# Two chained attention layers in one hand-synchronised kernel: group norm, split-precision q/k projections, key-major softmax attention across five engines, output projections

A Trainium2 kernel in raw Bass, reviewed for correctness before it was run.

## The reference

~~~python
import numpy as np
import jax
import jax.numpy as jnp
def _softmax(x, axis=-1):
    return jax.nn.softmax(x, axis=axis)
def _gelu(x):
    return jax.nn.gelu(x, approximate=True)
def _silu(x):
    return jax.nn.silu(x)
def _sigmoid(x):
    return jax.nn.sigmoid(x)
def _layernorm(x, axis=-1, eps=1e-5):
    m = jnp.mean(x, axis=axis, keepdims=True)
    v = jnp.var(x, axis=axis, keepdims=True)
    return (x - m) / jnp.sqrt(v + eps)
def _scatter_add(tgt, idx, src, axis=0):
    return tgt.at[idx].add(src)
def _segment_sum(src, seg, n):
    return jax.ops.segment_sum(src, seg, n)
kernel_name = 'mk_conv_seq_d2_conv_nchw512_6e242d'
def setup_inputs(seed: int = 0):
    np.random.seed(seed)
    _w = jnp.asarray
    def _rec_inputs():
        import jax
        import jax.numpy as jnp
        _gk = jax.random.key(seed)
        x = -0.0006537 + 1.001 * jax.random.normal(jax.random.fold_in(_gk, 1), (2, 512, 48, 48), jnp.float32)
        return x
    x = _rec_inputs()
    def _L0_conv_setup():
        import jax, jax.numpy as jnp
        import numpy as np
        B, C, H, W = (2, 512, 48, 48)
        HEADS = 8
        GROUPS = 32
        EPS = 1e-05
        def _group_norm(x, w, b):
            b_, c_, h_, w_ = x.shape
            xg = x.reshape(b_, GROUPS, c_ // GROUPS, h_, w_)
            mean = xg.mean(axis=(2, 3, 4), keepdims=True)
            var = xg.var(axis=(2, 3, 4), keepdims=True)
            xn = ((xg - mean) * jax.lax.rsqrt(var + EPS)).reshape(b_, c_, h_, w_)
            return xn * w[None, :, None, None] + b[None, :, None, None]
        key = jax.random.key(seed)
        ks = jax.random.split(key, 5)
        return {'x': jax.random.normal(ks[0], (B, C, H, W), jnp.float32), 'gn_w': jnp.ones((C,), jnp.float32), 'gn_b': jnp.zeros((C,), jnp.float32), 'qkv_w': jax.random.normal(ks[1], (3 * C, C), jnp.float32) / np.float32(np.sqrt(C)), 'qkv_b': jax.random.normal(ks[2], (3 * C,), jnp.float32) * 0.01, 'proj_w': jax.random.normal(ks[3], (C, C), jnp.float32) / np.float32(np.sqrt(C)), 'proj_b': jax.random.normal(ks[4], (C,), jnp.float32) * 0.01}
    _L0_conv_all = _L0_conv_setup()
    _L0_conv_in = {k: v for k, v in _L0_conv_all.items() if k in ('gn_w', 'gn_b', 'qkv_w', 'qkv_b', 'proj_w', 'proj_b', )}
    del _L0_conv_all
    def _L1_conv_setup():
        import jax, jax.numpy as jnp
        import numpy as np
        FREQ_DIM = 32
        TIME_DIM = 32
        HEADS = 8
        TWO_PI = 6.283185307179586
        def get_embeddings(B, H, W, freq_dim, time_dim, dtype):
            nf = freq_dim // 2
            ln_x = jnp.log2(jnp.arange(0, H * nf, dtype=jnp.float32))
            ln_x = ln_x.at[0].set(-2.0)
            ln_x = ln_x.reshape(H, nf).T
            ln_x = ln_x * jnp.arange(1, nf + 1, dtype=jnp.float32)[:, None]
            freq = jnp.stack([jnp.cos(ln_x), jnp.sin(ln_x)], axis=1).reshape(freq_dim, H)
            freq = jnp.broadcast_to(freq[None, :, :, None], (B, freq_dim, H, W))
            nt = time_dim // 2
            k = jnp.arange(0, nt, dtype=jnp.float32) + 0.5
            x = jnp.arange(0, nt * W, dtype=jnp.float32).reshape(W, nt).T
            theta = k[:, None] * x / (W * nt) * TWO_PI
            time = jnp.stack([jnp.cos(theta), jnp.sin(theta)], axis=1).reshape(time_dim, W)
            time = jnp.broadcast_to(time[None, :, None, :], (B, time_dim, H, W))
            return jnp.concatenate([freq, time], axis=1).astype(dtype)
        key = jax.random.key(seed)
        ks = jax.random.split(key, 6)
        B, C, H, W = (2, 512, 64, 32)
        qkC = C + FREQ_DIM + TIME_DIM
        inner = HEADS * 64
        return {'hidden_states': jax.random.normal(ks[0], (B, C, H, W), dtype=jnp.float32), 'Wq': jax.random.normal(ks[1], (qkC, inner), dtype=jnp.float32) * 0.02, 'Wk': jax.random.normal(ks[2], (qkC, inner), dtype=jnp.float32) * 0.02, 'Wv': jax.random.normal(ks[3], (C, inner), dtype=jnp.float32) * 0.02, 'Wout': jax.random.normal(ks[4], (inner, C), dtype=jnp.float32) * 0.02, 'bout': jnp.zeros((C,), dtype=jnp.float32)}
    _L1_conv_all = _L1_conv_setup()
    _L1_conv_in = {k: v for k, v in _L1_conv_all.items() if k in ('Wq', 'Wk', 'Wv', 'Wout', 'bout', )}
    del _L1_conv_all
    return {
        "x": x,
        "L0_conv_gn_w": _L0_conv_in["gn_w"],
        "L0_conv_gn_b": _L0_conv_in["gn_b"],
        "L0_conv_qkv_w": _L0_conv_in["qkv_w"],
        "L0_conv_qkv_b": _L0_conv_in["qkv_b"],
        "L0_conv_proj_w": _L0_conv_in["proj_w"],
        "L0_conv_proj_b": _L0_conv_in["proj_b"],
        "L1_conv_Wq": _L1_conv_in["Wq"],
        "L1_conv_Wk": _L1_conv_in["Wk"],
        "L1_conv_Wv": _L1_conv_in["Wv"],
        "L1_conv_Wout": _L1_conv_in["Wout"],
        "L1_conv_bout": _L1_conv_in["bout"],
    }
def reference(x, L0_conv_gn_w, L0_conv_gn_b, L0_conv_qkv_w, L0_conv_qkv_b, L0_conv_proj_w, L0_conv_proj_b, L1_conv_Wq, L1_conv_Wk, L1_conv_Wv, L1_conv_Wout, L1_conv_bout):
    import jax
    import jax.numpy as jnp
    def _L0_conv_ref(x, gn_w, gn_b, qkv_w, qkv_b, proj_w, proj_b):
        import jax, jax.numpy as jnp
        import numpy as np
        B, C, H, W = (2, 512, 48, 48)
        HEADS = 8
        GROUPS = 32
        EPS = 1e-05
        def _group_norm(x, w, b):
            b_, c_, h_, w_ = x.shape
            xg = x.reshape(b_, GROUPS, c_ // GROUPS, h_, w_)
            mean = xg.mean(axis=(2, 3, 4), keepdims=True)
            var = xg.var(axis=(2, 3, 4), keepdims=True)
            xn = ((xg - mean) * jax.lax.rsqrt(var + EPS)).reshape(b_, c_, h_, w_)
            return xn * w[None, :, None, None] + b[None, :, None, None]
        bx, cx, hx, wx = x.shape
        d = cx // HEADS
        n = hx * wx
        xn = _group_norm(x, gn_w, gn_b)
        y = jnp.einsum('oc,bchw->bohw', qkv_w, xn) + qkv_b[None, :, None, None]
        qkv = y.reshape(bx * HEADS, d, 3, n)
        q, k, v = (qkv[:, :, 0, :], qkv[:, :, 1, :], qkv[:, :, 2, :])
        scale = np.float32(1.0 / np.sqrt(d))
        w_attn = jax.nn.softmax(jnp.einsum('ncq,nck->nqk', q, k * scale), axis=2)
        a = jnp.einsum('nqk,nck->ncq', w_attn, v).reshape(bx, cx, hx, wx)
        out = jnp.einsum('oc,bchw->bohw', proj_w, a) + proj_b[None, :, None, None]
        return out + x
    def _L1_conv_ref(hidden_states, Wq, Wk, Wv, Wout, bout):
        import jax, jax.numpy as jnp
        import numpy as np
        FREQ_DIM = 32
        TIME_DIM = 32
        HEADS = 8
        TWO_PI = 6.283185307179586
        def get_embeddings(B, H, W, freq_dim, time_dim, dtype):
            nf = freq_dim // 2
            ln_x = jnp.log2(jnp.arange(0, H * nf, dtype=jnp.float32))
            ln_x = ln_x.at[0].set(-2.0)
            ln_x = ln_x.reshape(H, nf).T
            ln_x = ln_x * jnp.arange(1, nf + 1, dtype=jnp.float32)[:, None]
            freq = jnp.stack([jnp.cos(ln_x), jnp.sin(ln_x)], axis=1).reshape(freq_dim, H)
            freq = jnp.broadcast_to(freq[None, :, :, None], (B, freq_dim, H, W))
            nt = time_dim // 2
            k = jnp.arange(0, nt, dtype=jnp.float32) + 0.5
            x = jnp.arange(0, nt * W, dtype=jnp.float32).reshape(W, nt).T
            theta = k[:, None] * x / (W * nt) * TWO_PI
            time = jnp.stack([jnp.cos(theta), jnp.sin(theta)], axis=1).reshape(time_dim, W)
            time = jnp.broadcast_to(time[None, :, None, :], (B, time_dim, H, W))
            return jnp.concatenate([freq, time], axis=1).astype(dtype)
        B, C, H, W = hidden_states.shape
        emb = get_embeddings(B, H, W, FREQ_DIM, TIME_DIM, hidden_states.dtype)
        qk_hs = jnp.concatenate([hidden_states, emb], axis=1)
        S = H * W
        qk_hs = qk_hs.reshape(B, -1, S).transpose(0, 2, 1)
        v_hs = hidden_states.reshape(B, C, S).transpose(0, 2, 1)
        q = qk_hs @ Wq
        k = qk_hs @ Wk
        v = v_hs @ Wv
        hd_qk = q.shape[-1] // HEADS
        hd_v = v.shape[-1] // HEADS
        q = q.reshape(B, S, HEADS, hd_qk).transpose(0, 2, 1, 3)
        k = k.reshape(B, S, HEADS, hd_qk).transpose(0, 2, 1, 3)
        v = v.reshape(B, S, HEADS, hd_v).transpose(0, 2, 1, 3)
        scale = 1.0 / jnp.sqrt(jnp.asarray(hd_qk, dtype=q.dtype))
        scores = jnp.einsum('bhqd,bhkd->bhqk', q, k) * scale
        attn = jax.nn.softmax(scores, axis=-1)
        o = jnp.einsum('bhqk,bhkd->bhqd', attn, v)
        o = o.transpose(0, 2, 1, 3).reshape(B, S, HEADS * hd_v)
        o = o @ Wout + bout
        o = o.transpose(0, 2, 1).reshape(B, C, H, W)
        return o + hidden_states
    def _gn(v, G=32, eps=1e-5):
        B_, C_, H_, W_ = v.shape
        g = v.reshape(B_, G, C_ // G, H_, W_)
        m = jnp.mean(g, axis=(2, 3, 4), keepdims=True)
        s = jnp.var(g, axis=(2, 3, 4), keepdims=True)
        return ((g - m) / jnp.sqrt(s + eps)).reshape(v.shape)
    def _ln_c(v, eps=1e-6):
        m = jnp.mean(v, axis=1, keepdims=True)
        s = jnp.var(v, axis=1, keepdims=True)
        return (v - m) / jnp.sqrt(s + eps)
    def _ln_t(v, eps=1e-5):
        m = jnp.mean(v, axis=-1, keepdims=True)
        s = jnp.var(v, axis=-1, keepdims=True)
        return (v - m) / jnp.sqrt(s + eps)
    def _to_tokens(v):
        B_, C_, H_, W_ = v.shape
        return v.reshape(B_, C_, H_ * W_).transpose(0, 2, 1)
    def _from_tokens(t, like):
        B_, C_, H_, W_ = like.shape
        return t.transpose(0, 2, 1).reshape(B_, C_, H_, W_)
    x = _L0_conv_ref(x, L0_conv_gn_w, L0_conv_gn_b, L0_conv_qkv_w, L0_conv_qkv_b, L0_conv_proj_w, L0_conv_proj_b)
    x = _L1_conv_ref(x, L1_conv_Wq, L1_conv_Wk, L1_conv_Wv, L1_conv_Wout, L1_conv_bout)
    return x
_drawn_inputs = setup_inputs
def setup_inputs(seed=0):
    import zlib
    import numpy as np
    out = dict(_drawn_inputs(seed))
    spreads = {'L0_conv_gn_w': (1.0, 0.6), 'L0_conv_gn_b': (0.0, 0.1), 'L1_conv_bout': (0.0, 0.1)}
    factors = {'L0_conv_qkv_b': 5.713, 'L0_conv_proj_b': 5.627, 'L1_conv_Wq': 8.0, 'L1_conv_Wk': 8.0}
    for name, (base, spread) in spreads.items():
        noise = np.random.default_rng([zlib.crc32(name.encode()), seed]).standard_normal(out[name].shape)
        drawn = base * np.exp(spread * noise) if base else spread * noise
        out[name] = jnp.asarray(drawn.astype(out[name].dtype))
    for name, factor in factors.items():
        out[name] = (out[name] * factor).astype(out[name].dtype)
    return out
~~~

## The kernel

A first version; none has passed the check yet.

The kernel computes both layers for a batch of 2 with 512 channels and 2304 tokens. Group norm and the projections write q, k and v to DRAM scratch, with q and k split into a rounded float32r high part and a low remainder. Attention walks 48 blocks of 384 queries with keys on the partitions. ScalarE copies scores out of PSUM and exponentiates, VectorE keeps running maxima, GpSimd reduces them over partitions, and the subtraction is shared between VectorE and GpSimd. TensorE accumulates P·V and the denominators while scores for later blocks run 17 slots ahead, and the output projection is fused with the next layer's q/k/v projection.

~~~python
from contextlib import ExitStack
import concourse.bass as bass
from concourse import mybir
F32 = mybir.dt.float32
F32R = mybir.dt.float32r
ALU = mybir.AluOpType
ACT = mybir.ActivationFunctionType
AX = mybir.AxisListType
P = 128
B, C, HW = 2, 512, 48 * 48
T = B * HW
CT = C // P
D = 64
PAIRS = C // (2 * D)
GROUP = C // 32
CH = 384
NCH = T // CH
TT = CH // P
KT = HW // P
JB = HW // CH
KC = KT // 3
SLOTS = 2 * KC
NB = B * PAIRS * JB
SCALE = float(D) ** -0.5
GN_EPS = 1e-5
EXP_LAG = 8
PV_LAG = SLOTS + 5
PV_TILES = [list(range(3 * v // 2, 3 * (v + 1) // 2)) for v in range(SLOTS)]
DEN_AT = SLOTS - KT // 2
LAST_USE = [max(max(v for v in range(SLOTS) if set(PV_TILES[v]) & {3 * c, 3 * c + 1, 3 * c + 2}),
                DEN_AT + (3 * c + 2) // 2) for c in range(KC)]
def sb_(ctx, nc, name, shape, dt=F32):
    return ctx.enter_context(nc.sbuf_tensor(name, shape, dt))
def group_norm_stage(nc, x_sb, par, gmat, x_d):
    with ExitStack() as ctx:
        st = sb_(ctx, nc, "gn_stats", [P, B * CT, JB, 6])
        mv = sb_(ctx, nc, "gn_mv", [P, B * CT, 2])
        dif = sb_(ctx, nc, "gn_dif", [P, B * CT])
        vv = sb_(ctx, nc, "gn_var", [P, B * CT])
        sd = sb_(ctx, nc, "gn_sd", [P, B * CT])
        rs = sb_(ctx, nc, "gn_rstd", [P, B * CT])
        tmp = sb_(ctx, nc, "gn_tmp", [P, B * CT])
        aa = sb_(ctx, nc, "gn_scale", [P, B * CT])
        bb = sb_(ctx, nc, "gn_shift", [P, B * CT])
        pm = ctx.enter_context(nc.psum_tensor("gn_mean", [P, 512], F32))
        pv = ctx.enter_context(nc.psum_tensor("gn_pvar", [P, 512], F32))
        x_in = [ctx.enter_context(nc.semaphore(f"x_in{n}")) for n in range(B * CT)]
        stats = ctx.enter_context(nc.semaphore("stats"))
        mean_mm = ctx.enter_context(nc.semaphore("mean_mm"))
        var_mm = ctx.enter_context(nc.semaphore("var_mm"))
        dev_done = ctx.enter_context(nc.semaphore("dev_done"))
        var_done = ctx.enter_context(nc.semaphore("var_done"))
        root_done = ctx.enter_context(nc.semaphore("root_done"))
        step = ctx.enter_context(nc.semaphore("gn_step"))
        block = ctx.enter_context(nc.Block())
        N = B * CT
        @block.sync
        def _(sp):
            for n in range(N):
                b, c = divmod(n, CT)
                sp.dma_start(x_sb[:, c, b * HW:(b + 1) * HW],
                             x_d[c * P:(c + 1) * P, b * HW:(b + 1) * HW]).then_inc(x_in[n], 16)
        @block.tensor
        def _(pe):
            pe.wait_ge(stats, N)
            nc.tensor.matmul(pm[:, 0:N], gmat[:, :], mv[:, :, 0], start=True, stop=True).then_inc(mean_mm, 1)
            pe.wait_ge(dev_done, 1)
            nc.tensor.matmul(pv[:, 0:N], gmat[:, :], vv[:, :], start=True, stop=True).then_inc(var_mm, 1)
        @block.scalar
        def _(act):
            act.wait_ge(var_done, 1)
            nc.scalar.activation(sd[:, :], vv[:, :], ACT.Sqrt).then_inc(root_done, 1)
        @block.vector
        def _(dve):
            done = [0]
            def then(ins):
                done[0] += 1
                ins.then_inc(step, 1)
                return done[0]
            for n in range(N):
                b, c = divmod(n, CT)
                dve.wait_ge(x_in[n], 16)
                for j in range(JB):
                    k = then(nc.vector.bn_stats(st[:, n, j, :], x_sb[:, c, b * HW + j * CH:b * HW + (j + 1) * CH]))
            dve.wait_ge(step, k)
            for n in range(N):
                nc.vector.bn_aggr(mv[:, n, :], st[:, n, :, :]).then_inc(stats, 1)
            dve.wait_ge(stats, N)
            dve.wait_ge(mean_mm, 1)
            k = then(nc.vector.tensor_tensor(dif[:, :], mv[:, :, 0], pm[:, 0:N], ALU.subtract))
            dve.wait_ge(step, k)
            k = then(nc.vector.tensor_tensor(tmp[:, :], dif[:, :], dif[:, :], ALU.mult))
            dve.wait_ge(step, k)
            nc.vector.tensor_tensor(vv[:, :], tmp[:, :], mv[:, :, 1], ALU.add).then_inc(dev_done, 1)
            dve.wait_ge(var_mm, 1)
            nc.vector.tensor_scalar(vv[:, :], pv[:, 0:N], GN_EPS, None, ALU.add).then_inc(var_done, 1)
            dve.wait_ge(root_done, 1)
            k = then(nc.vector.reciprocal(rs[:, :], sd[:, :]))
            dve.wait_ge(step, k)
            k = then(nc.vector.tensor_tensor(tmp[:, :], rs[:, :], rs[:, :], ALU.mult))
            dve.wait_ge(step, k)
            dve.wait_ge(var_done, 1)
            k = then(nc.vector.tensor_tensor(tmp[:, :], tmp[:, :], vv[:, :], ALU.mult))
            dve.wait_ge(step, k)
            k = then(nc.vector.tensor_scalar(tmp[:, :], tmp[:, :], -0.5, 1.5, ALU.mult, ALU.add))
            dve.wait_ge(step, k)
            k = then(nc.vector.tensor_tensor(rs[:, :], rs[:, :], tmp[:, :], ALU.mult))
            dve.wait_ge(step, k)
            for b in range(B):
                s = slice(b * CT, (b + 1) * CT)
                k = then(nc.vector.tensor_tensor(aa[:, s], rs[:, s], par["gn_w"], ALU.mult))
            dve.wait_ge(step, k)
            k = then(nc.vector.tensor_tensor(tmp[:, :], aa[:, :], pm[:, 0:N], ALU.mult))
            dve.wait_ge(step, k)
            for b in range(B):
                s = slice(b * CT, (b + 1) * CT)
                k = then(nc.vector.tensor_tensor(bb[:, s], par["gn_b"], tmp[:, s], ALU.subtract))
            dve.wait_ge(step, k)
            for n in range(N):
                b, c = divmod(n, CT)
                xs = x_sb[:, c, b * HW:(b + 1) * HW]
                nc.vector.tensor_scalar(xs, xs, aa[:, n:n + 1], bb[:, n:n + 1], ALU.mult, ALU.add)
def load_stage(nc, loads):
    with ExitStack() as ctx:
        loaded = ctx.enter_context(nc.semaphore("const_loaded"))
        block = ctx.enter_context(nc.Block())
        @block.sync
        def _(sp):
            for dst, src in loads:
                sp.dma_start(dst, src).then_inc(loaded, 16)
            sp.wait_ge(loaded, 16 * len(loads))
def chunk_stage(nc, name, psum, bufs, src=None, out_proj=None, qkv=None):
    with ExitStack() as ctx:
        def sem(n):
            return ctx.enter_context(nc.semaphore(f"{name}_{n}"))
        xc, att, res, hl, vo = bufs["xc"], bufs["att"], bufs["res"], bufs["hl"], bufs["vo"]
        att_in = [sem(f"att_in{p}") for p in range(2)]
        res_in = [sem(f"res_in{p}") for p in range(2)]
        xc_ready = sem("xc_ready")
        out_mm = sem("out_mm")
        qk_mm = sem("qk_mm")
        v_mm = sem("v_mm")
        high_done = sem("high_done")
        low_done = sem("low_done")
        v_done = sem("v_done")
        q_stored, k_stored = sem("q_stored"), sem("k_stored")
        v_stored = [sem(f"v_stored{p}") for p in range(2)]
        x_stored = [sem(f"x_stored{p}") for p in range(2)]
        block = ctx.enter_context(nc.Block())
        MT = 2 * CT
        XR = CT if out_proj else 1
        def qk_bank(m):
            return psum[:, m % 4, 0:CH]
        def v_bank(p, tt):
            return psum[:, 4 + (TT * p + tt) % 2, 0:C]
        def out_bank(m):
            return psum[:, 6 + m % 2, 0:CH]
        @block.sync
        def _(sp):
            with sp.Fori(0, NCH // 2) as it:
                for p in range(2):
                    i = 2 * it + p
                    tok = bass.ds(i * CH, CH)
                    if out_proj:
                        sp.wait_ge(out_mm, CT * (2 * it))
                        sp.dma_start(att[p][:, :, :], out_proj["att"].rearrange("(c p) t -> p c t", p=P)[:, :, tok])\
                            .then_inc(att_in[p], 16)
                        sp.wait_ge(xc_ready, XR * (2 * it))
                        sp.dma_start(res[p][:, :, :], out_proj["res"].rearrange("(c p) t -> p c t", p=P)[:, :, tok])\
                            .then_inc(res_in[p], 16)
                for p in range(2):
                    i = 2 * it + p
                    tok = bass.ds(i * CH, CH)
                    if out_proj:
                        sp.wait_ge(xc_ready, XR * (i + 1))
                        sp.dma_start(out_proj["dst"].rearrange("(c p) t -> p c t", p=P)[:, :, tok], xc[p][:, :, :])\
                            .then_inc(x_stored[p], 16)
                    if qkv:
                        for half, stored in ((0, q_stored), (1, k_stored)):
                            sp.wait_ge(low_done, MT * i + CT * (half + 1))
                            sp.dma_start(
                                qkv["qk"].rearrange("m w p t -> p (m w) t")[:, half * MT:(half + 1) * MT, tok],
                                hl[half].rearrange("p m w t -> p (m w) t")).then_inc(stored, 16)
                        sp.wait_ge(v_done, TT * (i + 1))
                        sp.dma_start(qkv["v"][bass.ds(i * CH, CH), :].rearrange("(a p) d -> p a d", p=P),
                                     vo[p][:, :, :]).then_inc(v_stored[p], 16)
            for p in range(2):
                if out_proj:
                    sp.wait_ge(x_stored[p], 16 * (NCH // 2))
                if qkv:
                    sp.wait_ge(v_stored[p], 16 * (NCH // 2))
            if qkv:
                sp.wait_ge(q_stored, 16 * NCH)
                sp.wait_ge(k_stored, 16 * NCH)
        @block.tensor
        def _(pe):
            with pe.Fori(0, NCH // 2) as it:
                for p in range(2):
                    i = 2 * it + p
                    if out_proj:
                        pe.wait_ge(att_in[p], 16 * (it + 1))
                        for m in range(CT):
                            if m >= 2:
                                pe.wait_ge(xc_ready, XR * i + m - 1)
                            for c in range(CT):
                                mm = nc.tensor.matmul(out_bank(m), out_proj["w"][:, c, m * P:(m + 1) * P],
                                                      att[p][:, c, :], start=(c == 0), stop=(c == CT - 1))
                            mm.then_inc(out_mm, 1)
                    pe.wait_ge(xc_ready, XR * (i + 1))
                    if not qkv:
                        continue
                    for m in range(MT):
                        if m >= 4:
                            pe.wait_ge(low_done, MT * i + m - 3)
                        elif m == 0:
                            pe.wait_ge(low_done, MT * i)
                        for c in range(CT):
                            mm = nc.tensor.matmul(qk_bank(m), qkv["w"][:, c, m * P:(m + 1) * P], xc[p][:, c, :],
                                                  start=(c == 0), stop=(c == CT - 1 and not qkv["emb"]))
                        if qkv["emb"]:
                            e = qkv["emb"]
                            mm = nc.tensor.matmul(qk_bank(m), e["w"][:, m * P:(m + 1) * P],
                                                  e["x"][:, bass.ds(i * CH, CH)], start=False, stop=True)
                        mm.then_inc(qk_mm, 1)
                    for tt in range(TT):
                        if tt >= 2:
                            pe.wait_ge(v_done, TT * i + tt - 1)
                        elif tt == 0:
                            pe.wait_ge(v_done, TT * i)
                        for c in range(CT):
                            mm = nc.tensor.matmul(v_bank(p, tt), xc[p][:, c, tt * P:(tt + 1) * P], qkv["wv"][:, c, :],
                                                  start=(c == 0), stop=(c == CT - 1))
                        mm.then_inc(v_mm, 1)
        @block.scalar
        def _(act):
            if not qkv:
                return
            with act.Fori(0, NCH // 2) as it:
                for p in range(2):
                    i = 2 * it + p
                    for m in range(MT):
                        half, mm = divmod(m, CT)
                        if mm == 0:
                            act.wait_ge((q_stored, k_stored)[half], 16 * i)
                        act.wait_ge(qk_mm, MT * i + m + 1)
                        high = hl[half][:, mm, 0, :].bitcast(F32R)
                        if qkv["bias"] is not None:
                            a = nc.scalar.activation(high, qk_bank(m), ACT.Identity, bias=qkv["bias"][:, m:m + 1])
                        else:
                            a = nc.scalar.activation(high, qk_bank(m), ACT.Copy)
                        a.then_inc(high_done, 1)
        @block.vector
        def _(dve):
            with dve.Fori(0, NCH // 2) as it:
                for p in range(2):
                    i = 2 * it + p
                    if out_proj:
                        dve.wait_ge(res_in[p], 16 * (it + 1))
                        dve.wait_ge(x_stored[p], 16 * it)
                        if qkv:
                            dve.wait_ge(v_mm, TT * (2 * it))
                        for m in range(CT):
                            dve.wait_ge(out_mm, CT * i + m + 1)
                            nc.vector.scalar_tensor_tensor(
                                out=xc[p][:, m, :], in0=out_bank(m), scalar=out_proj["bias"][:, m:m + 1],
                                in1=res[p][:, m, :], op0=ALU.add, op1=ALU.add).then_inc(xc_ready, 1)
                    else:
                        dve.wait_ge(v_mm, TT * (2 * it))
                        nc.vector.tensor_copy(xc[p][:, :, :], src[:, :, bass.ds(i * CH, CH)]).then_inc(xc_ready, 1)
                    if not qkv:
                        continue
                    for m in range(MT):
                        half, mm = divmod(m, CT)
                        dve.wait_ge(high_done, MT * i + m + 1)
                        high, low = hl[half][:, mm, 0, :], hl[half][:, mm, 1, :].bitcast(F32R)
                        if qkv["bias"] is not None:
                            d = nc.vector.scalar_tensor_tensor(out=low, in0=qk_bank(m), scalar=qkv["bias"][:, m:m + 1],
                                                               in1=high, op0=ALU.add, op1=ALU.subtract)
                        else:
                            d = nc.vector.tensor_tensor(low, qk_bank(m), high, ALU.subtract)
                        d.then_inc(low_done, 1)
                    for tt in range(TT):
                        if tt == 0:
                            dve.wait_ge(v_stored[p], 16 * it)
                        dve.wait_ge(v_mm, TT * i + tt + 1)
                        if qkv["bv"] is not None:
                            d = nc.vector.tensor_tensor(vo[p][:, tt, :], v_bank(p, tt), qkv["bv"][:, :], ALU.add)
                        else:
                            d = nc.vector.tensor_copy(vo[p][:, tt, :], v_bank(p, tt))
                        d.then_inc(v_done, 1)
def attention_stage(nc, name, psum, bufs, qk_d, v_d, att_d):
    with ExitStack() as ctx:
        def sem(n):
            return ctx.enter_context(nc.semaphore(f"{name}_{n}"))
        kst, qst, vst, prob = bufs["kst"], bufs["qst"], bufs["vst"], bufs["prob"]
        run, fold, mx = bufs["run"], bufs["fold"], bufs["mx"]
        den, pvr, rec, ob = bufs["den"], bufs["pvr"], bufs["rec"], bufs["ob"]
        ones, sel = bufs["ones"], bufs["sel"]
        q_in = [sem(f"q_in{p}") for p in range(2)]
        k_in = [sem(f"k_in{c}") for c in range(KC)]
        v_in = [sem(f"v_in{c}") for c in range(KC)]
        scored = sem("scored")
        copied = sem("copied")
        maxed = sem("maxed")
        folded = sem("folded")
        mx_ready = sem("mx_ready")
        dve_shifted, pool_shifted = sem("dve_shifted"), sem("pool_shifted")
        exp_done = sem("exp_done")
        pv_done = sem("pv_done")
        den_copied, pv_copied = sem("den_copied"), sem("pv_copied")
        spread = sem("spread")
        inverted = sem("inverted")
        normed = sem("normed")
        stored = [sem(f"stored{p}") for p in range(2)]
        block = ctx.enter_context(nc.Block())
        def scored_count(g):
            return SLOTS + g + 1
        def pv_count(t, v):
            return 2 * SLOTS + SLOTS * t + v + 1
        def s_bank(g):
            return psum[:, 3 * (g % 2):3 * (g % 2) + 3, 0:CH]
        pv_bank = psum[:, 6, 0:CH]
        den_bank = psum[:, 7, 0:CH]
        def chunk_of(par, s):
            e, c = divmod(s, KC)
            return prob[par][:, e, 3 * c:3 * c + 3, :]
        def parity(par, s):
            return (par + s // SLOTS) % 2, s % SLOTS
        def on_vector(c):
            return c % 2 == 0
        @block.sync
        def _(sp):
            with sp.Fori(0, B) as b, sp.Fori(0, PAIRS) as hp:
                pair = b * PAIRS + hp
                for j in range(JB):
                    t = pair * JB + j
                    sp.wait_ge(scored, scored_count(SLOTS * t - SLOTS - 1))
                    for half in range(2):
                        sp.dma_start(
                            qst[j % 2][half * D:(half + 1) * D, :, :].bitcast(F32),
                            qk_d[bass.ds(hp, 1), :, :, bass.ds(b * HW + j * CH, CH)]
                            .rearrange("m w (e p) t -> p (m w e) t", e=2)).then_inc(q_in[j % 2], 16)
                    if j == 0:
                        for c in range(KC):
                            sp.wait_ge(scored, scored_count(SLOTS * (t - 1) + KC + c))
                            for w in range(2):
                                sp.dma_start(
                                    kst[w * D:(w + 1) * D, :, c * CH:(c + 1) * CH].bitcast(F32),
                                    qk_d[bass.ds(PAIRS + hp, 1), w, :, bass.ds(b * HW + c * CH, CH)]
                                    .rearrange("m (e p) t -> p (m e) t", e=2)).then_inc(k_in[c], 16)
                    if j == 1:
                        for c in range(KC):
                            sp.wait_ge(pv_done, pv_count(t - 2, LAST_USE[c]))
                            sp.dma_start(
                                vst[:, 3 * c:3 * c + 3, :],
                                v_d[bass.ds(b * HW + c * CH, CH), bass.ds(hp * P, P)]
                                .rearrange("(a p) d -> p a d", p=P)).then_inc(v_in[c], 16)
        @block.tensor
        def _(pe):
            pe.sem_inc(scored, SLOTS)
            pe.sem_inc(pv_done, 2 * SLOTS)
            def scores(t, par, s):
                bp, bs = parity(par, s)
                blk = t + s // SLOTS
                g = SLOTS * t + s
                e, c = divmod(bs, KC)
                if bs == 0:
                    pe.wait_ge(q_in[bp], 32 * (blk // 2 + 1))
                if e == 0:
                    pe.wait_ge(k_in[c], 32 * (blk // JB + 1))
                pe.wait_ge(copied, g - 1)
                pe.wait_ge(maxed, g - 1)
                for k in range(3):
                    for w in range(2):
                        mm = nc.tensor.matmul(psum[:, 3 * (s % 2) + k, 0:CH],
                                              kst[:, e, (3 * c + k) * P:(3 * c + k + 1) * P],
                                              qst[bp][:, 2 * w + e, :], start=(w == 0), stop=(w == 1))
                mm.then_inc(scored, 1)
            def spread_den(t):
                pe.wait_ge(den_copied, t + 1)
                nc.tensor.matmul(den_bank, sel[:, :], den[:, :], start=True, stop=True).then_inc(spread, 1)
            def weigh(t, par, v):
                if v == 0:
                    pe.wait_ge(pv_copied, t)
                for kt in PV_TILES[v]:
                    if kt % 3 == 0:
                        pe.wait_ge(v_in[kt // 3], 16 * (t // JB + 1))
                        pe.wait_ge(exp_done, SLOTS * t + KC + kt // 3 + 1)
                    for e in range(2):
                        mm = nc.tensor.matmul(psum[e * D:(e + 1) * D, 6, 0:CH], vst[:, kt, e * D:(e + 1) * D],
                                              prob[par][:, e, kt, :], start=(kt == 0), stop=(kt == KT - 1))
                if v >= DEN_AT:
                    j = v - DEN_AT
                    if j == 0:
                        pe.wait_ge(inverted, t)
                    for e in range(2):
                        for odd in range(2):
                            r = 64 * e + 32 * odd
                            mm = nc.tensor.matmul(psum[r:r + 32, 7, 0:CH], ones[:, :],
                                                  prob[par][:, e, 2 * j + odd, :], start=(j == 0),
                                                  stop=(j == KT // 2 - 1), tile_position=(0, r))
                mm.then_inc(pv_done, 1)
            def body(t, par, n_scores=SLOTS, first=False):
                for v in range(SLOTS):
                    if v < n_scores and v == 0:
                        scores(t, par, PV_LAG)
                    if v == 0 and not first:
                        spread_den(t - 1)
                    weigh(t, par, v)
                    if v < n_scores and v > 0:
                        scores(t, par, PV_LAG + v)
            for s in range(2):
                first_scores(pe, nc, psum, kst, qst, q_in, k_in, s, scored)
            for s in range(2, PV_LAG):
                scores(0, 0, s)
            body(0, 0, first=True)
            with pe.Fori(0, (NB - 4) // 2) as it:
                for p in range(2):
                    body(2 * it + 1 + p, 1 - p)
            for t in range(NB - 3, NB):
                body(t, t % 2, n_scores=max(0, min(SLOTS, SLOTS * (NB - t) - PV_LAG)))
            spread_den(NB - 1)
        @block.scalar
        def _(act):
            def copy(t, par, s):
                bp, bs = parity(par, s)
                blk = t + s // SLOTS
                g = SLOTS * t + s
                act.wait_ge(scored, scored_count(g))
                act.wait_ge(pv_done, pv_count(blk - 2, LAST_USE[bs % KC]))
                nc.scalar.activation(chunk_of(bp, bs), s_bank(s), ACT.Copy).then_inc(copied, 1)
            def exponential(t, par, s):
                e, c = divmod(s, KC)
                u = 2 * t + e
                mine = sum(on_vector(x) == on_vector(c) for x in range(KC))
                before = sum(on_vector(x) == on_vector(c) for x in range(c))
                act.wait_ge(dve_shifted if on_vector(c) else pool_shifted, mine * u + before + 1)
                x = chunk_of(par, s)
                nc.scalar.activation(x, x, ACT.Exp, scale=SCALE).then_inc(exp_done, 1)
            def evacuate(t):
                act.wait_ge(pv_done, pv_count(t, SLOTS - 1))
                act.wait_ge(spread, t)
                nc.scalar.activation(den[:, :], den_bank, ACT.Copy).then_inc(den_copied, 1)
                act.wait_ge(normed, t)
                nc.scalar.activation(pvr[:, :], pv_bank, ACT.Copy).then_inc(pv_copied, 1)
            def store(t, par):
                pair = t // JB
                pair_row, j_off = (pair % PAIRS) * P, (pair // PAIRS) * HW + (t % JB) * CH
                act.wait_ge(normed, t + 1)
                act.dma_start(att_d[bass.ds(pair_row, P), bass.ds(j_off, CH)], ob[par][:, :])\
                    .then_inc(stored[par], 16)
            def body(t, par, n_copies=SLOTS, first=False):
                for k in range(SLOTS):
                    if k < n_copies:
                        copy(t, par, EXP_LAG + k)
                    if k == PV_LAG - 1 - EXP_LAG and not first:
                        evacuate(t - 1)
                    exponential(t, par, k)
                if not first:
                    store(t - 1, 1 - par)
            for s in range(EXP_LAG):
                copy(0, 0, s)
            body(0, 0, first=True)
            with act.Fori(0, (NB - 2) // 2) as it:
                for p in range(2):
                    body(2 * it + 1 + p, 1 - p)
            body(NB - 1, (NB - 1) % 2, n_copies=SLOTS - EXP_LAG)
            evacuate(NB - 1)
            store(NB - 1, (NB - 1) % 2)
            for p in range(2):
                act.wait_ge(stored[p], 16 * (NB // 2))
        @block.gpsimd
        def _(pool):
            with pool.Fori(0, NB // 2) as it:
                for par in range(2):
                    t = 2 * it + par
                    for e in range(2):
                        u = 2 * t + e
                        pool.wait_ge(folded, 2 * (u + 1))
                        if par == 0:
                            pool.wait_ge(dve_shifted, 3 * (2 * t))
                            pool.wait_ge(pool_shifted, 3 * (2 * t))
                        else:
                            pool.wait_ge(dve_shifted, 3 * (u - 1))
                            pool.wait_ge(pool_shifted, 3 * (u - 1))
                        nc.gpsimd.partition_all_reduce(mx[e][:, :], fold[e][:, :], P, bass.bass_isa.ReduceOp.max)\
                            .then_inc(mx_ready, 1)
                        for c in range(KC):
                            if on_vector(c):
                                continue
                            pool.wait_ge(mx_ready, u + 1)
                            pool.wait_ge(copied, SLOTS * t + KC * e + c + 1)
                            x = prob[par][:, e, 3 * c:3 * c + 3, :]
                            nc.gpsimd.tensor_tensor(x, x, mx[e][:, :].unsqueeze(1).broadcast_to([P, 3, CH]),
                                                    ALU.subtract).then_inc(pool_shifted, 1)
        @block.vector
        def _(dve):
            def maximum(t, par, s, first_units=False):
                g = SLOTS * t + s
                e, c = divmod(s % SLOTS, KC)
                u = 2 * t + s // KC
                dve.wait_ge(scored, scored_count(g))
                r = run[e]
                if c == 0:
                    if not (first_units and s < SLOTS):
                        dve.wait_ge(folded, 2 * (u - 1))
                    nc.vector.tensor_copy(r[:, :, :], s_bank(s)).then_inc(maxed, 1)
                else:
                    dve.wait_ge(maxed, g)
                    nc.vector.tensor_tensor(r[:, :, :], s_bank(s), r[:, :, :], ALU.max).then_inc(maxed, 1)
                if c == KC - 1:
                    dve.wait_ge(maxed, g + 1)
                    if not (first_units and s < SLOTS):
                        dve.wait_ge(mx_ready, u - 1)
                    nc.vector.tensor_tensor(fold[e][:, :], r[:, 0, :], r[:, 1, :], ALU.max).then_inc(folded, 1)
                    dve.wait_ge(folded, 2 * u + 1)
                    nc.vector.tensor_tensor(fold[e][:, :], fold[e][:, :], r[:, 2, :], ALU.max).then_inc(folded, 1)
            def shift(t, par, s):
                e, c = divmod(s, KC)
                if not on_vector(c):
                    return
                dve.wait_ge(mx_ready, 2 * t + e + 1)
                dve.wait_ge(copied, SLOTS * t + s + 1)
                x = chunk_of(par, s)
                nc.vector.tensor_tensor(x, x, mx[e][:, :].unsqueeze(1).broadcast_to([P, 3, CH]),
                                        ALU.subtract).then_inc(dve_shifted, 1)
            def norm(t, par, first=False):
                dve.wait_ge(spread, t + 1)
                dve.wait_ge(normed, t)
                nc.vector.reciprocal(rec[:, :], den_bank).then_inc(inverted, 1)
                dve.wait_ge(inverted, t + 1)
                dve.wait_ge(pv_copied, t + 1)
                if not first:
                    dve.wait_ge(stored[par], 16 * (t // 2))
                nc.vector.tensor_tensor(ob[par][:, :], pvr[:, :], rec[:, :], ALU.mult).then_inc(normed, 1)
            def body(t, par, n_max=SLOTS, first=False):
                for k in range(SLOTS):
                    if k < n_max:
                        maximum(t, par, EXP_LAG + k, first_units=first)
                    if k == PV_LAG - EXP_LAG and not first:
                        norm(t - 1, 1 - par)
                    shift(t, par, k)
            for s in range(EXP_LAG):
                maximum(0, 0, s, first_units=True)
            body(0, 0, first=True)
            with dve.Fori(0, (NB - 2) // 2) as it:
                for p in range(2):
                    body(2 * it + 1 + p, 1 - p)
            body(NB - 1, (NB - 1) % 2, n_max=SLOTS - EXP_LAG)
            norm(NB - 1, (NB - 1) % 2)
def first_scores(pe, nc, psum, kst, qst, q_in, k_in, s, scored):
    if s == 0:
        pe.wait_ge(q_in[0], 32)
    pe.wait_ge(k_in[s], 32)
    for k in range(3):
        for w in range(2):
            mm = nc.tensor.matmul(psum[:, 3 * s + k, 0:CH], kst[:, 0, (3 * s + k) * P:(3 * s + k + 1) * P],
                                  qst[0][:, 2 * w, :], start=(w == 0), stop=(w == 1))
    mm.then_inc(scored, 1)
def program(nc, x, params, qkv_w, qkv_bv, proj_w, w1, w1v, w1e, wout, emb, consts, out):
    def dram(name, shape, dt=F32):
        return nc.dram_tensor(name, shape, dt, kind="Internal").ap()
    qk_d = dram("qk_scratch", (2 * CT, 2, P, T))
    v_d = dram("v_scratch", (T, C))
    att_d = dram("att_scratch", (C, T))
    h_d = dram("h_scratch", (C, T))
    with ExitStack() as ctx:
        const_sb = sb_(ctx, nc, "const_sb", [P, 32 + P + P])
        par_sb = sb_(ctx, nc, "par_sb", [P, 2 * CT + 2 * CT + CT + CT])
        ones, sel, gmat = const_sb[:, 0:32], const_sb[:, 32:32 + P], const_sb[:, 32 + P:32 + 2 * P]
        load_stage(nc, [(const_sb[:, :], consts), (par_sb[:, :], params)])
        par = {"gn_w": par_sb[:, 0:CT], "gn_b": par_sb[:, CT:2 * CT], "qkv_b": par_sb[:, 2 * CT:4 * CT],
               "proj_b": par_sb[:, 4 * CT:5 * CT], "bout": par_sb[:, 5 * CT:6 * CT]}
        def weights(w):
            return w.rearrange("(c p) n -> p c n", p=P)
        def chunk_bufs(c2, stage, out_proj, qkv):
            def two(name, shape):
                return [sb_(c2, nc, f"{name}{i}_{stage}", shape) for i in range(2)]
            return {"xc": two("xc", [P, CT, CH]),
                    "att": two("attc", [P, CT, CH]) if out_proj else None,
                    "res": two("resc", [P, CT, CH]) if out_proj else None,
                    "hl": two("hl", [P, CT, 2, CH]) if qkv else None,
                    "vo": two("vo", [P, TT, C]) if qkv else None}
        def attention(layer):
            with ExitStack() as c2:
                psum = c2.enter_context(nc.psum_tensor(f"psum_att{layer}", [P, 8, 512], F32))
                def two(name, shape, dt=F32):
                    return [sb_(c2, nc, f"{name}{i}_{layer}", shape, dt) for i in range(2)]
                bufs = {"kst": sb_(c2, nc, f"kst_{layer}", [P, 2, HW], F32R), "qst": two("qst", [P, 4, CH], F32R),
                        "vst": sb_(c2, nc, f"vst_{layer}", [P, KT, P]), "prob": two("prob", [P, 2, KT, CH]),
                        "run": two("run", [P, 3, CH]), "fold": two("fold", [P, CH]), "mx": two("mx", [P, CH]),
                        "den": sb_(c2, nc, f"den_{layer}", [P, CH]), "pvr": sb_(c2, nc, f"pvr_{layer}", [P, CH]),
                        "rec": sb_(c2, nc, f"rec_{layer}", [P, CH]), "ob": two("ob", [P, CH]),
                        "ones": ones, "sel": sel}
                attention_stage(nc, f"att{layer}", psum, bufs, qk_d, v_d, att_d)
        with ExitStack() as c1:
            x_sb = sb_(c1, nc, "x_sb", [P, CT, T])
            wq = sb_(c1, nc, "wq0", [P, CT, 3 * C])
            bv = sb_(c1, nc, "bv0", [P, C])
            load_stage(nc, [(wq[:, :, :], weights(qkv_w)), (bv[:, :], qkv_bv.partition_broadcast(P))])
            group_norm_stage(nc, x_sb, par, gmat, x)
            psum = c1.enter_context(nc.psum_tensor("psum_0", [P, 8, 512], F32))
            chunk_stage(nc, "l0", psum, chunk_bufs(c1, "l0", False, True), src=x_sb,
                        qkv={"w": wq[:, :, 0:2 * C], "wv": wq[:, :, 2 * C:3 * C], "bias": par["qkv_b"], "bv": bv,
                             "emb": None, "qk": qk_d, "v": v_d})
        attention(0)
        with ExitStack() as c1:
            wo = sb_(c1, nc, "wo0", [P, CT, C])
            wq = sb_(c1, nc, "wq1", [P, CT, 2 * C])
            wv = sb_(c1, nc, "wv1", [P, CT, C])
            we = sb_(c1, nc, "we1", [P, 2 * C])
            em = sb_(c1, nc, "em1", [P, T])
            load_stage(nc, [(wo[:, :, :], weights(proj_w)), (wq[:, :, :], weights(w1)), (wv[:, :, :], weights(w1v)),
                            (we[:, :], w1e), (em[:, 0:HW], emb), (em[:, HW:T], emb)])
            psum = c1.enter_context(nc.psum_tensor("psum_1", [P, 8, 512], F32))
            chunk_stage(nc, "l1", psum, chunk_bufs(c1, "l1", True, True),
                        out_proj={"w": wo, "bias": par["proj_b"], "att": att_d, "res": x, "dst": h_d},
                        qkv={"w": wq, "wv": wv, "bias": None, "bv": None, "emb": {"w": we, "x": em},
                             "qk": qk_d, "v": v_d})
        attention(1)
        with ExitStack() as c1:
            wo = sb_(c1, nc, "wo1", [P, CT, C])
            load_stage(nc, [(wo[:, :, :], weights(wout))])
            psum = c1.enter_context(nc.psum_tensor("psum_2", [P, 8, 512], F32))
            chunk_stage(nc, "l2", psum, chunk_bufs(c1, "l2", True, False),
                        out_proj={"w": wo, "bias": par["bout"], "att": att_d, "res": h_d, "dst": out})
def position_embedding(np):
    f = np.float32
    n, side = 16, 48
    lx = np.log2(np.maximum(np.arange(side * n), 1).astype(f))
    lx[0] = -2.0
    lx = lx.reshape(side, n).T * np.arange(1, n + 1, dtype=f)[:, None]
    freq = np.stack([np.cos(lx), np.sin(lx)], 1).reshape(2 * n, side, 1)
    xx = np.arange(0, n * side, dtype=f).reshape(side, n).T
    th = (np.arange(n, dtype=f) + f(0.5))[:, None] * xx / f(side * n) * f(6.283185307179586)
    time = np.stack([np.cos(th), np.sin(th)], 1).reshape(2 * n, 1, side)
    e = np.zeros((P, side, side), f)
    e[0:2 * n] = freq
    e[2 * n:4 * n] = time
    return e.reshape(P, side * side)
def constants(np):
    f = np.float32
    sel = np.zeros((P, P), f)
    for e in range(2):
        sel[64 * e, 64 * e:64 * e + 64] = 1
        sel[64 * e + 32, 64 * e:64 * e + 64] = 1
    g = np.kron(np.eye(P // GROUP, dtype=f), np.full((GROUP, GROUP), 1.0 / GROUP, f))
    return np.ascontiguousarray(np.concatenate([np.ones((P, 32), f), sel, g], 1))
def kernel(x, L0_conv_gn_w, L0_conv_gn_b, L0_conv_qkv_w, L0_conv_qkv_b, L0_conv_proj_w, L0_conv_proj_b,
           L1_conv_Wq, L1_conv_Wk, L1_conv_Wv, L1_conv_Wout, L1_conv_bout):
    import numpy as np
    import concourse.bacc as bacc
    from concourse.bass_utils import run_bass_kernel_spmd
    def cols(v):
        return np.asarray(v).reshape(-1, P).T
    qkv_w = np.asarray(L0_conv_qkv_w).reshape(8, D, 3, C).transpose(3, 2, 0, 1).reshape(C, 3 * C)
    qkv_b = np.asarray(L0_conv_qkv_b).reshape(8, D, 3).transpose(2, 0, 1).reshape(3 * C)
    wqk = np.concatenate([np.asarray(L1_conv_Wq), np.asarray(L1_conv_Wk)], 1)
    we = np.zeros((P, 2 * C), np.float32)
    we[0:D] = wqk[C:C + D]
    arrays = {
        "x": np.asarray(x).transpose(1, 0, 2, 3).reshape(C, T),
        "params": np.concatenate([cols(L0_conv_gn_w), cols(L0_conv_gn_b), cols(qkv_b[0:2 * C]),
                                  cols(L0_conv_proj_b), cols(L1_conv_bout)], 1),
        "qkv_w": qkv_w,
        "qkv_bv": qkv_b[2 * C:3 * C],
        "proj_w": np.asarray(L0_conv_proj_w).T,
        "w1": wqk[0:C], "w1v": np.asarray(L1_conv_Wv), "w1e": we,
        "wout": np.asarray(L1_conv_Wout),
        "emb": position_embedding(np),
        "consts": constants(np),
    }
    nc = bacc.Bacc("TRN2", target_bir_lowering=False, num_devices=1)
    arrays = {f"in_{k}": np.ascontiguousarray(v) for k, v in arrays.items()}
    ins = {k[3:]: nc.dram_tensor(k, v.shape, F32, kind="ExternalInput").ap() for k, v in arrays.items()}
    out = nc.dram_tensor("out_y", (C, T), F32, kind="ExternalOutput").ap()
    program(nc, **ins, out=out)
    r = run_bass_kernel_spmd(nc, [arrays], core_ids=[0])
    y = np.asarray(r.results[0]["out_y"])
    return np.ascontiguousarray(y.reshape(C, B, 48, 48).transpose(1, 0, 2, 3))
~~~

## The check

The check is the build for the chip, then a run in the instruction-level simulator with its race detector on. The run must end, and the outputs must be finite and agree with the reference within bounds. The ways it can end:

A. it passes
B. a data race: two accesses to the same memory (SBUF, PSUM or DRAM) that nothing orders, a PSUM bank conflict among them
C. a semaphore race: a wait that different increments can meet, or an increment or clear that is not ordered with a wait and can change what the wait sees
D. deadlock or hang: instructions wait on each other for ever, whether the build finds the cycle, the simulator stops, or the run times out
E. NaN or inf turns up in an output or on the way
F. wrong values: finite, but they differ from the reference by more than the check allows
G. a read of memory that was never written or still holds another tile's data, or an access out of bounds
H. the build refuses the kernel: no space, an operand or instruction that the hardware rules do not allow, or a check of the builder such as low-precision accumulation
I. the chip stops the program with an error

## The review, before the run

**Score banks, the least trusted place.** `s_bank(g)` is three PSUM banks, chosen by the parity of g.
- TensorE writes them after `pe.wait_ge(copied, g - 1)` and `pe.wait_ge(maxed, g - 1)`. Both readers of g-2 are then finished, so write against read is safe.
- The readers are ScalarE in `copy` and VectorE in `maximum`. Each waits only for `scored_count(g)`, plus waits unrelated to the other reader's access to this bank.
- `copy` never waits on `maxed`, and `maximum` never waits on `copied` for the same g. Both are released by the same matmul and read the same three banks on all 128 partitions, up to 576 times per layer.
- The bytes are not in conflict, because both only read. The Trainium skill's PSUM page, however, counts ScalarE-read against VectorE-read on one bank and quadrant as a collision.
- Elsewhere the two engines are chained. `low` waits `high_done`, and `reciprocal(rec, den_bank)` follows `spread`, which follows `den_copied`.

**Other PSUM banks.**
- Bank 6 is restarted only after `pv_copied >= t`.
- Bank 7 goes from accumulation to ScalarE copy (`pv_done`), to `spread_den` (`den_copied`), to reciprocal (`spread`), to the next accumulation (`inverted >= t`).
- The e halves and the 32-row denominator strips use separate quadrants, so their starts do not clear each other.
- Projection banks 0–3, 4–5 and 6–7 are guarded by `low_done`, `v_done` and `xc_ready`.

**Counts.**
- Scores: 17 in the prologue, 46×12 for t=0..45, then 7, which is 576 = 48×12.
- Copies and maxima: 8 + 47×12 + 4 = 576.
- The initial increments of 12 and 24 keep early targets valid. The first K loads need 7..12, and the first copies need at most 24.
- `LAST_USE` is [4, 5, 7, 8, 10, 11] and covers both P·V and denominator reads.

**Deadlock.** At block t, `scores(17)` needs copy 12t+15, which ScalarE reaches at k=7. `evacuate(t-1)` follows at k=8, and `norm(t-1)` at VectorE k=9 needs the spread issued at v=0 and the `pv_copied` of that `evacuate(t-1)`, besides waits on earlier blocks. The stricter even-block wait in GpSimd needs `shift(t-1, 10)`, which does not depend on the pending reduce. V for a new pair loads at j=1, after that block's q and before anything that waits on its weights. No cycle appears.

**SBUF reuse.**
- q loads wait for all scores of block t-2.
- K loads wait for the previous pair's e=1 chunk.
- V loads wait for `pv_done`.
- `mx`, `fold`, `run`, `den`, `pvr`, `rec` and `ob` each have a return wait.
- `hl`, `vo`, `xc`, `att` and `res` wait for the store, consuming matmul or, for `res`, consuming VectorE instruction of their last use.
- The last group-norm `tensor_scalar` has no increment and relies on the block boundary.

**Semaphores.** Each is raised by one engine or DMA queue. `q_stored` has one transfer in flight, because the next needs `high_done`, which waits for it.

**Space.** Attention uses about 175 KB per partition, layer 0 about 150 KB and layer 1 about 130 KB. All fit. PSUM is exactly eight banks, allocated after the norm tensors are released.

**Layouts and numerics.** The 8×64×3 regrouping matches the reference. The stacked high/low K against both q parts yields all four products. `sel` adds the even and odd denominators. The embedding rows are padded with zeros, and maxima are subtracted before Exp. Every tile is written before it is read.

**Build.** Float32r tiles are filled by DMA through an F32 view, which avoids a casting DMA. A producer-rounding check, or the denominator `tile_position`, could still object.

The main doubt is whether the race detector treats the unordered reads of one bank as a conflict.

A 0.34, B 0.42, C 0.03, D 0.04, E 0.01, F 0.04, G 0.02, H 0.09, I 0.01

Forecast: B.

## The result

The version failed with a data race.

~~~text
PsumBankConflict: PSUM bank conflict (core 0): Activation READ(psum_att0) and the earlier DVE READ(psum_att0) both use PSUM bank 0, partitions 0-31, and nothing orders them: the earlier instruction is DVE instruction #223 and engine Activation is only synchronized with DVE instructions through #222. Two engines may not access one 2048-byte PSUM bank within the same 32-partition quadrant at the same time, reads included and whether or not their bytes overlap (here partitions 0-127 on DVE and 0-127 on Activation): the bank is one single-ported RAM per partition and the hardware does not arbitrate. On trn2 the NEFF runs to completion and NRT reports TRAINIUM_NC_ERROR_TYPE_PSUM_COLLISION (NRT_EXEC_COMPLETED_WITH_ERR, code 1004), a colliding read can return corrupted data and a colliding Activation or DVE write is mostly dropped; measured for every pairing of a PE write, an Activation read or write and a DVE read or write in one block, clean across quadrants and across banks. Order the two with a semaphore wait, or put them on different banks. (neuron-cc's scheduler fences such pairs, in a pass concourse does not run; Tile serializes the accesses to each PSUM bank.)
Prior Instruction I-2780 : DVE TensorCopy wait:S[att0_scored]>=13 out=[dt.float32@run0_0_set:[[1152, 128], [1, 1152]]] in=[dt.float32@psum_att0_set:[[4096, 128], [512, 3], [1, 384]]]  update:S[att0_maxed]++1
Current Instruction I-2207 : ACT Activation wait:S[att0_pv_done]>=5 out=[dt.float32@prob0_0_set:[[13824, 128], [1, 1152]]] in=[dt.float32@psum_att0_set:[[4096, 128], [512, 3], [1, 384]], 0, 1, 0] func=ActivationFunctionType.Copy  update:S[att0_copied]++1
~~~

## The repair

A later version passed the same check. Against the failing version:

~~~diff
--- before.py
+++ after.py
@@ -303,6 +303,7 @@
         copied = sem("copied")
         maxed = sem("maxed")
         folded = sem("folded")
+        reducing = sem("reducing")
         mx_ready = sem("mx_ready")
         dve_shifted, pool_shifted = sem("dve_shifted"), sem("pool_shifted")
         exp_done = sem("exp_done")
@@ -369,7 +370,6 @@
                 if e == 0:
                     pe.wait_ge(k_in[c], 32 * (blk // JB + 1))
                 pe.wait_ge(copied, g - 1)
-                pe.wait_ge(maxed, g - 1)
                 for k in range(3):
                     for w in range(2):
                         mm = nc.tensor.matmul(psum[:, 3 * (s % 2) + k, 0:CH],
@@ -426,7 +426,7 @@
                 bp, bs = parity(par, s)
                 blk = t + s // SLOTS
                 g = SLOTS * t + s
-                act.wait_ge(scored, scored_count(g))
+                act.wait_ge(maxed, g + 1)
                 act.wait_ge(pv_done, pv_count(blk - 2, LAST_USE[bs % KC]))
                 nc.scalar.activation(chunk_of(bp, bs), s_bank(s), ACT.Copy).then_inc(copied, 1)
             def exponential(t, par, s):
@@ -483,6 +483,7 @@
                         else:
                             pool.wait_ge(dve_shifted, 3 * (u - 1))
                             pool.wait_ge(pool_shifted, 3 * (u - 1))
+                        pool.sem_inc(reducing, 1)
                         nc.gpsimd.partition_all_reduce(mx[e][:, :], fold[e][:, :], P, bass.bass_isa.ReduceOp.max)\
                             .then_inc(mx_ready, 1)
                         for c in range(KC):
~~~

## Which parts matter

Each of these was run through the same check:

- only the part of the repair at lines 306 to 306 (from `mx_ready = sem("mx_ready")`) of the failing version: failed with a data race, as before
- only the part of the repair at lines 372 to 372 (from `pe.wait_ge(maxed, g - 1)`) of the failing version: failed with a data race, as before
- only the part of the repair at lines 429 to 429 (from `act.wait_ge(scored, scored_count(g))`) of the failing version: passed the check

## Why

**The fault.** Each score chunk g lands in three PSUM banks, `psum[:, 3 * (g % 2):3 * (g % 2) + 3, 0:CH]`, and two engines read them. ScalarE's `copy` moves them to `prob` after

`act.wait_ge(scored, scored_count(g))`

VectorE's `maximum` reads them after

`dve.wait_ge(scored, scored_count(g))`

Both waits are met by the same increment, the one on TensorE's last matmul of the chunk. `copy` also waits on `pv_done`, which only protects `prob`. Nothing makes either reader wait for the other's access to the same chunk. TensorE's waits on `copied` and `maxed` order both readers before the next write to the banks. They do not order the readers between themselves.

**Reading the message.**
- The VectorE instruction waits for `scored` at 13. `scored_count(g)` is 12 + g + 1, so g = 0: the first `maximum` of the prologue, a `tensor_copy` into `run[0]`.
- The ScalarE instruction waits for `pv_done` at 5. For block 0, `pv_count(-2, LAST_USE[c])` is 24 − 24 + `LAST_USE[c]` + 1. `LAST_USE` is [4, 5, 7, 8, 10, 11], so c = 0, and g is 0 or 6.
- g = 6 is excluded. Its scores are written only after `pe.wait_ge(maxed, g - 1)`, that is `maxed` of at least 5, so VectorE's read of g = 0 would already be ordered before it. The message is therefore about the two readers of chunk 0.
- `pe.sem_inc(pv_done, 2 * SLOTS)` has put 24 into `pv_done`, so the wait for 5 holds nothing back at this point. The `scored` increment alone releases both reads.
- Bank 0, partitions 0-31, is the first bank and quadrant they share. Both span partitions 0-127.

The same code serves all 48 × 12 = 576 chunks of a layer, so the pair recurs throughout; the message is about the first.

**What cures it.** The line that matters is

`act.wait_ge(maxed, g + 1)`

in place of ScalarE's `scored` wait. VectorE raises `maxed` once per chunk, so g + 1 means that its read of chunk g has completed. The `scored` wait can go, because VectorE waited for it before raising `maxed`. The reverse case was already ordered: VectorE reads chunk g+2 only after TensorE writes it, and that write waits for `copied` of at least g + 1. The two readers now alternate on a bank. This line alone passed the check. It is a cure and not a silencing, since it adds a real completion order.

**What has nothing to do with it.**
- Removing `pe.wait_ge(maxed, g - 1)` alone failed as before. Once `copy` waits for `maxed`, the `copied` wait implies it, so the removal is a tidy-up. Without the new wait it would also drop TensorE's order after VectorE's read.
- Declaring `reducing` alone failed as before.
- `pool.sem_inc(reducing, 1)` was not run on its own. The one-line version passed without it, and no wait on `reducing` appears in the code or the diff.

**Not settled.** The purpose of `reducing` is not shown. Neither is the time lost by putting ScalarE's copy behind VectorE's read. The opposite order, with `maximum` waiting on `copied`, was not run.

## On a chip

Yes, it would do harm wherever the two reads overlap. The Trainium skill's page "PSUM — Partial Sum Buffer" reports that a ScalarE read together with a VectorE read of one bank and quadrant raised the collision error on 20 of 20 executes when the streams overlapped. The run then ends with status 1004 and colliding readers mostly get wrong data; how often the two reads would overlap in this kernel was not measured.

## The review in hindsight

The review named the fault and chose the right letter. The deciding step was to treat the two readers as a pair, after clearing writer against reader: "`copy` never waits on `maxed`, and `maximum` never waits on `copied` for the same g." It then saw that one matmul releases both, and it checked the other banks read by the two engines, where `high_done` before `low` and `den_copied` before `spread` give a chain.

The weak point is the weighting. It left 0.34 on passing because of "whether the race detector treats the unordered reads of one bank as a conflict". That was a fair unknown about the tool, but the check says it looks for PSUM bank conflicts, and the PSUM page counts reads against reads among them. With the missing wait established from the code, more weight on B was supported.

It could also have worked out the first instance with numbers. At g = 0 ScalarE's `pv_done` target is 5 while the initial increment is already 24, so that wait cannot separate the readers even by accident.

## What to carry to other kernels

When two engines read the same PSUM bank, look for a wait that orders the readers with each other as well as with the writer: the bank and quadrant are the unit of conflict, reads included. Two consumers released by the same semaphore value are not ordered with each other by it, however well the producer waits for both before it writes again. Chaining the second reader to the first one's completion count, as `act.wait_ge(maxed, g + 1)` does, was enough here and made the writer's wait on the first reader redundant.
